# Low-order halves of the routed down-projection weights: moved from the vector engine to a scalar-engine negate plus an accumulating DMA, with the semaphores re-counted

A Trainium2 kernel in raw Bass, reviewed for correctness before it was run.

## The reference

~~~python
import numpy as np
import jax
import jax.numpy as jnp
def _softmax(x, axis=-1):
    return jax.nn.softmax(x, axis=axis)
def _gelu(x):
    return jax.nn.gelu(x, approximate=True)
def _silu(x):
    return jax.nn.silu(x)
def _sigmoid(x):
    return jax.nn.sigmoid(x)
def _layernorm(x, axis=-1, eps=1e-05):
    m = jnp.mean(x, axis=axis, keepdims=True)
    v = jnp.var(x, axis=axis, keepdims=True)
    return (x - m) / jnp.sqrt(v + eps)
def _scatter_add(tgt, idx, src, axis=0):
    return tgt.at[idx].add(src)
def _segment_sum(src, seg, n):
    return jax.ops.segment_sum(src, seg, n)
kernel_name = 'mk_gps_d1_gnn_r16_05cc9f'
def setup_inputs(seed: int=0):
    np.random.seed(seed)
    _w = jnp.asarray
    def _rec_inputs():
        import jax
        import jax.numpy as jnp
        _gk = jax.random.key(seed)
        x = -6.415e-05 + 1 * jax.random.normal(jax.random.fold_in(_gk, 1), (625, 1024), jnp.float32)
        _s = jax.random.randint(jax.random.fold_in(_gk, 2), (10000,), 0, 625, jnp.int32)
        _d = jax.random.randint(jax.random.fold_in(_gk, 3), (10000,), 0, 625, jnp.int32)
        _loop = jnp.arange(625, dtype=jnp.int32)
        src = jnp.concatenate([_s, _d, _loop])
        dst = jnp.concatenate([_d, _s, _loop])
        _o = jnp.argsort(dst, stable=True)
        src = src[_o]
        dst = dst[_o]
        return (x, src, dst)
    x, src, dst = _rec_inputs()
    def _L0_gnn_setup():
        import jax, jax.numpy as jnp
        import numpy as np
        NEG_SLOPE = 0.1
        EPS = 1e-05
        key = jax.random.key(seed)
        k1, k2, k3, k4, k5 = jax.random.split(key, 5)
        N, E, DIN, DOUT = (625, 10000, 1024, 1024)
        x = jax.random.normal(k1, (N, DIN), dtype=jnp.float32)
        W = jax.random.normal(k2, (DIN, DOUT), dtype=jnp.float32) * 0.02
        a = jax.random.normal(k3, (1, 2 * DOUT), dtype=jnp.float32) * 0.02
        src = jax.random.randint(k4, (E,), 0, N, dtype=jnp.int64)
        dst = jax.random.randint(k5, (E,), 0, N, dtype=jnp.int64)
        return {'x': x, 'W': W, 'a': a, 'src': src, 'dst': dst}
    _L0_gnn_all = _L0_gnn_setup()
    _L0_gnn_in = {k: v for k, v in _L0_gnn_all.items() if k in ('W', 'a')}
    del _L0_gnn_all
    def _L0_mix_setup():
        import jax, jax.numpy as jnp
        import numpy as np
        B, N, D, H = (4, 256, 1024, 16)
        HD = D // H
        def _kernel(x):
            return jax.nn.elu(x) + 1.0
        key = jax.random.key(seed)
        k1, k2, k3, k4 = jax.random.split(key, 4)
        x = jax.random.normal(k1, (B, N, D), dtype=jnp.float32)
        w_qkv = jax.random.normal(k2, (3 * D, D), dtype=jnp.float32) * (1.0 / np.sqrt(D))
        w_out = jax.random.normal(k3, (D, D), dtype=jnp.float32) * (1.0 / np.sqrt(D))
        b_out = jax.random.normal(k4, (D,), dtype=jnp.float32) * 0.01
        return {'x': x, 'w_qkv': w_qkv, 'w_out': w_out, 'b_out': b_out}
    _L0_mix_all = _L0_mix_setup()
    _L0_mix_in = {k: v for k, v in _L0_mix_all.items() if k in ('w_qkv', 'w_out', 'b_out')}
    del _L0_mix_all
    def _L0_ffn_setup():
        import jax, jax.numpy as jnp
        import numpy as np
        B, S, H = (4, 128, 1024)
        E, K = (8, 2)
        I_R, I_S = (4 * H, 8 * H)
        CAP_FACTOR = 1.25
        SCALE = 1.0
        key = jax.random.key(seed)
        ks = jax.random.split(key, 9)
        std = 0.02
        return {'x': jax.random.normal(ks[0], (B, S, H), jnp.float32), 'router_w': std * jax.random.normal(ks[1], (E, H), jnp.float32), 'rg': std * jax.random.normal(ks[2], (E, H, I_R), jnp.float32), 'ru': std * jax.random.normal(ks[3], (E, H, I_R), jnp.float32), 'rd': std * jax.random.normal(ks[4], (E, I_R, H), jnp.float32), 'sg': std * jax.random.normal(ks[5], (H, I_S), jnp.float32), 'su': std * jax.random.normal(ks[6], (H, I_S), jnp.float32), 'sd': std * jax.random.normal(ks[7], (I_S, H), jnp.float32)}
    _L0_ffn_all = _L0_ffn_setup()
    _L0_ffn_in = {k: v for k, v in _L0_ffn_all.items() if k in ('router_w', 'rg', 'ru', 'rd', 'sg', 'su', 'sd')}
    del _L0_ffn_all
    return {'x': x, 'src': src, 'dst': dst, 'L0_gnn_W': _L0_gnn_in['W'], 'L0_gnn_a': _L0_gnn_in['a'], 'L0_mix_w_qkv': _L0_mix_in['w_qkv'], 'L0_mix_w_out': _L0_mix_in['w_out'], 'L0_mix_b_out': _L0_mix_in['b_out'], 'L0_ffn_router_w': _L0_ffn_in['router_w'], 'L0_ffn_rg': _L0_ffn_in['rg'], 'L0_ffn_ru': _L0_ffn_in['ru'], 'L0_ffn_rd': _L0_ffn_in['rd'], 'L0_ffn_sg': _L0_ffn_in['sg'], 'L0_ffn_su': _L0_ffn_in['su'], 'L0_ffn_sd': _L0_ffn_in['sd']}
def reference(x, src, dst, L0_gnn_W, L0_gnn_a, L0_mix_w_qkv, L0_mix_w_out, L0_mix_b_out, L0_ffn_router_w, L0_ffn_rg, L0_ffn_ru, L0_ffn_rd, L0_ffn_sg, L0_ffn_su, L0_ffn_sd):
    import jax
    import jax.numpy as jnp
    def _L0_gnn_ref(x, W, a, src, dst):
        import jax, jax.numpy as jnp
        import numpy as np
        NEG_SLOPE = 0.1
        EPS = 1e-05
        N = x.shape[0]
        d = W.shape[1]
        h = x @ W
        a_l, a_r = (a[0, :d], a[0, d:])
        al = h @ a_l
        ar = h @ a_r
        e = jnp.exp(-jax.nn.leaky_relu(al[src] + ar[dst], negative_slope=NEG_SLOPE))
        rowsum = jax.ops.segment_sum(e, src, num_segments=N)
        h_prime = jax.ops.segment_sum(e[:, None] * h[dst], src, num_segments=N)
        h_prime = h_prime / (rowsum[:, None] + EPS)
        return jax.nn.elu(h_prime)
    def _L0_mix_ref(x, w_qkv, w_out, b_out):
        import jax, jax.numpy as jnp
        import numpy as np
        B, N, D, H = (4, 256, 1024, 16)
        HD = D // H
        def _kernel(x):
            return jax.nn.elu(x) + 1.0
        b, n, d = x.shape
        qkv = x @ w_qkv.T
        qkv = qkv.reshape(b, n, 3, H, HD)
        q, k, v = (qkv[:, :, 0], qkv[:, :, 1], qkv[:, :, 2])
        q = _kernel(q)
        k = _kernel(k)
        kv = jnp.einsum('bnhd,bnhm->bhdm', k, v)
        z = 1.0 / (jnp.einsum('bnhd,bhd->bnh', q, k.sum(axis=1)) + 1e-06)
        out = jnp.einsum('bnhd,bhdm,bnh->bnhm', q, kv, z)
        out = out.reshape(b, n, d)
        return out @ w_out.T + b_out
    def _L0_ffn_ref(x, router_w, rg, ru, rd, sg, su, sd):
        import jax, jax.numpy as jnp
        import numpy as np
        B, S, H = (4, 128, 1024)
        E, K = (8, 2)
        I_R, I_S = (4 * H, 8 * H)
        CAP_FACTOR = 1.25
        SCALE = 1.0
        b, s, h = x.shape
        T = b * s
        capacity = max(int(CAP_FACTOR * T / E), 1)
        xf = x.reshape(T, h)
        eps = jnp.finfo(x.dtype).eps
        xn = xf * jax.lax.rsqrt(jnp.mean(xf * xf, axis=-1, keepdims=True) + eps)
        logits = xn @ router_w.T
        probs = jax.nn.softmax(logits, axis=-1)
        topk_p, topk_i = jax.lax.top_k(probs, K)
        rw = topk_p / jnp.sum(topk_p, axis=-1, keepdims=True)
        one_hot = jax.nn.one_hot(topk_i, E, dtype=x.dtype)
        mask = one_hot.sum(1)
        wdense = (one_hot * rw[..., None]).sum(1)
        sel = mask.T.astype(bool)
        order = jnp.argsort(~sel, axis=1, stable=True)
        dispatch = order[:, :capacity]
        count = sel.sum(axis=1)
        valid = (jnp.arange(capacity)[None, :] < count[:, None]).astype(x.dtype)
        xg = xf[dispatch]
        gate = jax.nn.silu(jnp.einsum('ech,ehi->eci', xg, rg))
        up = jnp.einsum('ech,ehi->eci', xg, ru)
        eout = jnp.einsum('eci,eih->ech', gate * up, rd)
        w = jnp.take_along_axis(wdense.T, dispatch, axis=1)
        contrib = eout * (w * valid)[..., None]
        routed = jnp.zeros_like(xf).at[dispatch.reshape(-1)].add(contrib.reshape(-1, h))
        shared = jax.nn.silu(x @ sg) * (x @ su) @ sd
        return shared + SCALE * routed.reshape(b, s, h)
    xn = _layernorm(x, axis=-1)
    x = x + _L0_gnn_ref(xn, L0_gnn_W, L0_gnn_a, src, dst) + _L0_mix_ref(xn[None], L0_mix_w_qkv, L0_mix_w_out, L0_mix_b_out)[0]
    x = x + _L0_ffn_ref(_layernorm(x, axis=-1)[None], L0_ffn_router_w, L0_ffn_rg, L0_ffn_ru, L0_ffn_rd, L0_ffn_sg, L0_ffn_su, L0_ffn_sd)[0]
    return x
_drawn_inputs = setup_inputs
def setup_inputs(seed=0):
    import zlib
    import numpy as np
    out = dict(_drawn_inputs(seed))
    spreads = {}
    factors = {'L0_mix_b_out': 2.704}
    for name, (base, spread) in spreads.items():
        noise = np.random.default_rng([zlib.crc32(name.encode()), seed]).standard_normal(out[name].shape)
        drawn = base * np.exp(spread * noise) if base else spread * noise
        out[name] = jnp.asarray(drawn.astype(out[name].dtype))
    for name, factor in factors.items():
        out[name] = (out[name] * factor).astype(out[name].dtype)
    return out
~~~

## The kernel before

This version passed the check below.

Parts that the change does not touch are left out, as marked.

~~~python
from contextlib import ExitStack
import numpy as np
import concourse.bass as bass
from concourse import mybir
F32 = mybir.dt.float32
F32R = mybir.dt.float32r
BF16 = mybir.dt.bfloat16
F16 = mybir.dt.float16
I32 = mybir.dt.int32
U32 = mybir.dt.uint32
ALU = mybir.AluOpType
ACT = mybir.ActivationFunctionType
AXX = mybir.AxisListType.X
P = 128
N = 625
TP = 125
NT = N // TP
D = 1024
KT = D // P
HALF = 512
E = 8
CAP = int(1.25 * N / E)
GROWS = 112
IR = 4 * D
IS = 8 * D
NE = 20625
U16 = mybir.dt.uint16
EC = NE // P
REST = NE - P * EC
EG = 27
NG = 6
ECP = EG * NG
LOW, HIGH = 16.0, 65536.0
SC = (N + 1) // 2
NP2 = 626
HALVES = ((0, 314), (314, 312))
HEADS = 16
HD = 64
PAIRS = HEADS // 2
EPS = 1e-5
RMS_EPS = float(np.finfo(np.float32).eps)
FMAX = float(np.finfo(np.float32).max)
SLOPE = 0.1
Q = 4
U = 30
TOGETHER = 2
RING = 10
RAW = 3
BLK = 15
STEPS = E * Q
USED0 = RING + 1
ONE = 1
A0, X0, R0 = 0, 2, 6
T_BANK = (A0 + 1, A0)
TB = (5, 6, 7)
GW = 256
G_K, G_V, G_Q, G_OUT = 4, 8, 12, 16
ACT_CHUNKS = (3, 5, 7, 9, 11, 13, 15, 17, 19, 21, 23, 25)
SLOTS = 7
DVE_ONEHOTS = 2 * EG - len(ACT_CHUNKS)
VW = P + 2
FE_Q = 4 * NT
TRIPLES = ((0, 3), (3, 3), (6, 2))
RANK_BANK, TOK_BANK = 0, 1
AGG_BANK = (7, 0, 1, 2)
V_BANK = (3, 4, 1, 2, 0)
KV_BANK = (3, 4, 1)
Q_PARTS = ((0, 1), (2,), (3,), ())
Q_BANK = (7, 2, 0, 3, 4, 1)
ATT_BANK = ((4, 1, 7), (2, 0, 3))
class Order:
    def __init__(self, s, gate, sd, rd, a_bank, s_bank):
        self.s, self.gate, self.sd, self.rd = s, gate, sd, rd
        self.a_bank = a_bank
        self.s_bank = s_bank
        self.s_end = (s + 2, s + 4)
        self.a_end = (gate[0] + 8, gate[1] + 8)
        self.silu_s, self.silu_r = (0, 4) if s < gate[0] else (2, 0)
        self.last_unit = [max(u for u in range(U) if self.source(u)[0] == b) for b in range(BLK)]
    def shared(self, u):
        return self.s <= u < self.s + 4
    def source(self, u):
        def rows(half):
            return lambda t: t[:, half * 1024:(half + 1) * 1024]
        def columns(j):
            return lambda t: t[:].rearrange("p (k n) -> p k n", k=KT)[:, :, j * P:(j + 1) * P]
        if self.shared(u):
            return (self.s + (u - self.s) % 2 * 2) // 2, columns((u - self.s) // 2)
        return u // 2, rows(u % 2)
    def view(self, t, u):
        return t[:].rearrange("p (k n) -> p k n", k=KT) if self.shared(u) else t[:]
def count(e, q, per_step, n):
    return e * (Q * per_step) + (q * per_step + n)
STEP = Order(s=0, gate=(4, 12), sd=20, rd=22, a_bank=(A0, R0), s_bank=(X0, X0 + 2, R0, X0))
LAST = Order(s=24, gate=(0, 8), sd=28, rd=16, a_bank=(A0, X0), s_bank=(X0, X0 + 2, R0, A0))
def build(nc, x, src, dst, W, a, w_qkv, w_out, b_out, router_w, rg, ru, rd, sg, su, sd, out):
    ctx = ExitStack()
    sems = {}
    def sem(name):
        if name not in sems:
            sems[name] = ctx.enter_context(nc.semaphore(name))
        return sems[name]
    cursor = [16512]
    def place(name, shape, dt, at=None):
        size = int(np.prod(shape[1:])) * mybir.dt.size(dt)
        size = (size + 31) // 32 * 32
        off = cursor[0] if at is None else at
        if at is None:
            cursor[0] += size
        return nc.alloc_sbuf_tensor_at(name, shape, dt, offset=off)
    def here():
        return cursor[0]
    resid = place("resid", [TP, NT, D], F32)
    ident = place("ident", [P, P], F32)
# ... lines 115 to 121 left out
    raw_at = here()
    raw = [place(f"raw{r}", [P, 2048], F32) for r in range(RAW)]
    shared_at = here()
    yT_hi = place("yT_hi", [P, KT, NP2], F32R)
# ... lines 126 to 147 left out
    C = place("C", [TP, NT, SC, 2], F32)
# ... lines 149 to 191 left out
    KV = place("KV", [P, PAIRS, VW], F32)
# ... lines 193 to 228 left out
    S = place("S", [TP, NT, E, CAP], BF16, at=conv_at + 4 * 4096)
# ... lines 230 to 244 left out
    PS = [ctx.enter_context(nc.psum_tensor(f"ps{b}", [P, HALF], F32)) for b in range(8)]
    y_rows = nc.dram_tensor("y_rows", [N, D], F32).ap()
    eout_d = nc.dram_tensor("eout_d", [(E + 1) * CAP, D], F32).ap()
# ... lines 248 to 268 left out
    def proj_n(g, t):
        return NT * (g if g < G_Q else g - (G_OUT - G_Q)) + t + 1
    OUT0 = 2 * NT + 4 * (G_OUT + 2 - G_K)
    YT0 = OUT0 + 2 * NT + 4 * 2
    def fill_w(g, i):
        return 2 * NT + 4 * (g - G_K) + i if g < G_OUT + 2 else OUT0 + 2 * NT + 4 * (g - G_OUT - 2) + i
    def fill_banks(n):
        return TB if n < 2 * NT or n >= YT0 else TB[:2]
    def fill_bank(n):
        return PS[fill_banks(n)[n % len(fill_banks(n))]]
    def tokens_part(hi, lo, n, j):
        t, half = divmod(j, 2)
        s = (slice(None), slice(4 * half, 4 * half + 4), slice(t * TP, (t + 1) * TP))
        return hi[s], lo[s], fill_bank(n)[:, 0:4 * TP].rearrange("p (k n) -> p k n", k=4)
    def weights_part(g, i):
        ks = slice(2 * i, 2 * i + 2)
        return (wT_hi[g % 2][:, ks, :], wT_lo[g % 2][:, ks, :],
                fill_bank(fill_w(g, i))[:, 0:2 * GW].rearrange("p (k n) -> p k n", k=2))
    def quarter(g):
        return wl[g // 2][:].rearrange("p (k n) -> p k n", k=KT)[:, :, (g % 2) * GW:(g % 2 + 1) * GW]
    block = ctx.enter_context(nc.Block())
    @block.sync
    def _(sp):
        sp.dma_start(src_i[:, 0:EC], src[0:P * EC].rearrange("(p c) -> p c", p=P)).then_inc(sem("src_in"), 16)
        sp.dma_start(dst_i[:, 0:EC], dst[0:P * EC].rearrange("(p c) -> p c", p=P)).then_inc(sem("dst_in"), 16)
        sp.wait_ge(sem("pad_set"), 2)
        sp.dma_start(src_i[0:REST, EC:ECP], src[P * EC:NE].rearrange("(p c) -> p c", p=REST)).then_inc(sem("src_in"), 16)
        sp.dma_start(dst_i[0:REST, EC:ECP], dst[P * EC:NE].rearrange("(p c) -> p c", p=REST)).then_inc(sem("dst_in"), 16)
        for t in range(NT):
            sp.dma_start(resid[:, t, :], x_t[t]).then_inc(sem("x_in"), 16)
        for n, v in enumerate(loads):
            if n in (2, 3):
                sp.wait_ge(sem("w_lo"), 2 * (n - 1))
            elif n >= 4:
                sp.wait_ge(sem("turned"), fill_w(2 * n - 3, 3) + 1)
            d = wl[n % 2][:].rearrange("p (k n) -> p k n", k=v.shape[1])
            sp.dma_start(d, v).then_inc(sem(f"wl_in{n % 2}"), 16)
        for t in range(NT):
            sp.wait_ge(sem("y_done"), t + 1)
            sp.dma_start(y_rows_t[t], y[:, t, :]).then_inc(sem("y_stored"), 16)
        sp.wait_ge(sem("fe_used"), FE_Q + 2 * PAIRS)
        def step(e, q, order=STEP):
            shared = [sg_v[e * Q + q], su_v[e * Q + q]]
            inner = [v[e, q * 2 + b][:, 4 * i:4 * i + 4, :] for b in range(2) for v in (rg_v, ru_v) for i in range(2)]
            down = [rd_v[e, q][:, 2 * r:2 * r + 2, :] for r in range(4)]
            blocks = (shared + inner + [sd_v[e * Q + q]] + down if order is STEP else
                      inner + down + shared + [sd_v[e * Q + q]])
            for b, v in enumerate(blocks):
                if b >= RAW:
                    sp.wait_ge(sem("lo_done"), count(e, q, U, U + order.last_unit[b - RAW] + 1))
                else:
                    sp.wait_ge(sem("lo_done"), count(e, q, U, STEP.last_unit[b - RAW + BLK] + 1))
                sp.dma_start(raw[b % RAW][:].rearrange("p (k n) -> p k n", k=v.shape[1]),
                             v).then_inc(sem(f"raw_in{b % RAW}"), 16)
        with sp.Fori(0, E - 1) as e:
            for q in range(Q):
                step(e, q)
        for q in range(Q):
            step(E - 1, q, LAST if q == Q - 1 else STEP)
        for t in range(NT):
            sp.wait_ge(sem("sd_added"), count(E - 1, Q - 1, 2 * NT, 2 * t + 2 + ONE))
            sp.dma_start(out_t[t], resid[:, t, :]).then_inc(sem("out_stored"), 16)
        sp.wait_ge(sem("out_stored"), 16 * NT)
    @block.gpsimd
    def _(pool):
        chain = [0]
        def link(ins):
            chain[0] += 1
            ins.then_inc(sem("pool_chain"), 1)
            pool.wait_ge(sem("pool_chain"), chain[0])
        nc.gpsimd.memset(src_i[:, EC:ECP], -2).then_inc(sem("pad_set"), 1)
        nc.gpsimd.memset(dst_i[:, EC:ECP], -2).then_inc(sem("pad_set"), 1)
        nc.gpsimd.iota(iota_h[:], [[1, 640]], base=0, channel_multiplier=0,
                       allow_small_or_imprecise_dtypes=True).then_inc(sem("iota_done"), 1)
        pool.dma_start(a_bc[:], a[0, :].partition_broadcast(TP)).then_inc(sem("a_in"), 16)
        pool.dma_start(rw_in[:], router_w).then_inc(sem("rw_in"), 16)
        link(nc.gpsimd.memset(tok_cur[:], 0))
        nc.gpsimd.memset(pos_u[:], 0).then_inc(sem("pos_clear"), 1)
# ... lines 347 to 362 left out
        nc.gpsimd.memset(rwT[:].bitcast(F32), 0.0).then_inc(sem("const_done"), 1)
        pool.wait_ge(sem("rwT_ps"), 1)
        pool.dma_start(b_bc[:], b_out.partition_broadcast(TP)).then_inc(sem("b_in"), 16)
        pool.wait_ge(sem("b_in"), 16)
        pool.wait_ge(sem("xn_done"), NT)
        for t in range(NT):
            nc.gpsimd.tensor_tensor(resid[:, t, :], resid[:, t, :], b_bc[:], ALU.add).then_inc(sem("biased"), 1)
        pool.wait_ge(sem("agg_ps"), 2 * NT)
        nc.gpsimd.memset(vv[:, :, :, P:VW], 1.0).then_inc(sem("v_ones"), 1)
        pool.wait_ge(sem("y_stored"), 16 * NT)
        link(nc.gpsimd.memset(eout[:], 0.0))
        pool.sem_inc(sem("eout_clear"), 1)
        pool.wait_ge(sem("tok_done"), 1)
        def gather():
            nc.gpsimd.indirect_dma_start(
                out=xg[:], out_offset=None, in_=y_rows,
                in_offset=bass.IndirectOffsetOnAxis(ap=tok_cur[:, 0:1], axis=0)).then_inc(sem("xg_in"), 16)
        link(nc.gpsimd.tensor_copy(tok_cur[0:CAP, :], tok_u[:, 0:1]))
        gather()
        def turn_over(e):
            pool.wait_ge(sem("rd_added"), e * (2 * Q) + 2)
            pool.wait_ge(sem("xgT_ps"), e * 2 + 2)
            pool.sem_inc(sem("turns"), 1)
            nc.gpsimd.tensor_copy(eout_st[:], eout[:]).then_inc(sem("eout_copied"), 1)
            pool.wait_ge(sem("eout_copied"), e + 1)
            pool.sem_inc(sem("turns"), 1)
            nc.gpsimd.memset(eout[:], 0.0).then_inc(sem("eout_clear"), 1)
            pool.dma_start(eout_d[bass.ds(e * CAP, CAP), :], eout_st[:]).then_inc(sem("eout_stored"), 16)
            pool.wait_ge(sem("eout_stored"), e * 16 + 16)
        with pool.Fori(0, E - 1) as e:
            turn_over(e)
            pool.sem_inc(sem("turns"), 1)
            nc.gpsimd.tensor_copy(tok_cur[0:CAP, :], tok_u[:, bass.ds(e + 1, 1)]).then_inc(sem("tok_copied"), 1)
            pool.wait_ge(sem("tok_copied"), e + 1)
            pool.sem_inc(sem("turns"), 1)
            gather()
        turn_over(E - 1)
        pool.wait_ge(sem("rd_added"), 2 * Q * E + 2)
        pool.dma_start(eout_d[E * CAP:(E + 1) * CAP, :], eout[:]).then_inc(sem("eout_stored"), 16)
        pool.wait_ge(sem("eout_stored"), 16 * (E + 1))
        for t in range(NT):
            for c in range(2):
                nc.gpsimd.indirect_dma_start(
                    out=got[c][t][:], out_offset=None, in_=eout_d,
                    in_offset=bass.IndirectOffsetOnAxis(ap=pos_u[:, c, t:t + 1], axis=0)).then_inc(
                        sem(f"g_in{c}_{t}"), 16)
    @block.scalar
    def _(act):
        def count_group(gr, between):
            for i, c in enumerate(ACT_CHUNKS):
                col = gr * EG + c
                slot_free(act, gr, c)
                if i >= 2:
                    act.wait_ge(sem("onehot_act"), gr * len(ACT_CHUNKS) + i - 1)
                elif i == 0 and gr:
                    act.wait_ge(sem("onehot_act"), gr * len(ACT_CHUNKS))
                nc.scalar.activation(sq_s[i % 2][:, 0:314], iota_h[:, 0:314], ACT.Square,
                                     bias=src_n[:, col:col + 1]).then_inc(sem("sq_s"), 1)
                act.wait_ge(sem("sq_s"), gr * len(ACT_CHUNKS) + i + 1)
                nc.scalar.activation(oh_s[slot(gr, c)][:, 0:314], sq_s[i % 2][:, 0:314], ACT.Relu, scale=dig_n[:, col:col + 1],
                                     bias=dig_f[:, col:col + 1]).then_inc(sem("onehot_act"), 1)
                if i == len(ACT_CHUNKS) // 2 and between:
# ... lines 425 to 438 left out
        def first_std():
            act.wait_ge(sem("var_done"), 1)
            nc.scalar.activation(rstd[:].unsqueeze(2), mv[:, :, 1:2], ACT.Sqrt).then_inc(sem("std_done"), 1)
        def split_hi(n, part):
            act.wait_ge(sem("turned"), n + 1)
            nc.scalar.copy(part[0], part[2]).then_inc(sem("turned_hi"), 1)
        def w_part(g, i):
            split_hi(fill_w(g, i), weights_part(g, i))
# ... lines 447 to 478 left out
        for dt in range(NT):
            if dt < 4:
                w_part(G_K + 3, dt)
            act.wait_ge(sem("z_done"), dt + 1)
            nc.scalar.activation(zt[dt % 2][:], zt[dt % 2][:], ACT.Exp, scale=-1.0).then_inc(sem("ez_done"), 1)
        for t in range(NT):
            feature_exp(NT + t, TP, HALF)
# ... lines 486 to 498 left out
        for n in range(2 * PAIRS):
# ... lines 500 to 504 left out
            if n >= 2:
                for part in Q_PARTS[i]:
                    w_part(G_Q + g + 1, part)
        for i in range(4):
            w_part(G_OUT + 1, i)
# ... lines 510 to 525 left out
                nc.scalar.activation(sq[:], y[:, t, :], ACT.Square,
                                     accum_out=rr["ms"][:, t:t + 1]).then_inc(sem("ms_done"), 1)
        def rms_root():
            act.wait_ge(sem("rms_done"), 1)
            nc.scalar.activation(rr["r"][:, 0:NT], rr["ms"][:, 0:NT], ACT.Sqrt).then_inc(sem("rms_sqrt"), 1)
        def logits_out(hf):
            act.wait_ge(sem("lgT_ps"), hf + 1)
            o, w = HALVES[hf]
            nc.scalar.copy(lgT[:, o:o + w], PS[hf][0:2 * E, 0:w]).then_inc(sem("lgT_out"), 1)
        def softmax_exp():
            act.wait_ge(sem("lg_done"), 1)
            nc.scalar.activation(rt["pr"][:], rt["lg"][:], ACT.Exp).then_inc(sem("pr_done"), 1)
        def step(e, q, order=STEP, routing=False):
            def hi(u):
                r, part = order.source(u)
                act.wait_ge(sem(f"raw_in{r % RAW}"), count(e, q, 16 * BLK // RAW, 16 * (r // RAW + 1)))
                act.wait_ge(sem("unit_used"), count(e, q, U, u + 1 - RING + USED0))
                nc.scalar.copy(order.view(c_hi[u % RING], u), part(raw[r % RAW])).then_inc(sem("hi_done"), 1)
            def silu_routed(b):
                act.wait_ge(sem("unit_used"), count(e, q, U, order.a_end[b] + USED0))
                act.wait_ge(sem("h_done"), count(e, q, 2, b + ONE))
                nc.scalar.activation(r_silu[:], PS[order.a_bank[b]][0:CAP, :], ACT.Silu).then_inc(sem("silu_done"), 1)
            def silu_shared(n):
                if n % 2 == 0:
                    act.wait_ge(sem("s_half"), count(e, q, 2, n // 2 + 1))
                else:
                    act.wait_ge(sem("unit_used"), count(e, q, U, order.s_end[n // 2] + USED0))
                act.wait_ge(sem("sh_mult"), count(e, q, 4, max(n - 1, 0) + ONE))
                w = HALVES[n % 2][1]
                nc.scalar.activation(s_silu[n % 2][:, 0:w], PS[order.s_bank[n]][:, 0:w],
                                     ACT.Silu).then_inc(sem("silu_done"), 1)
            def turned_hi(b):
                act.wait_ge(sem("t_done"), count(e, q, 2, b + 1))
                nc.scalar.copy(hT_hi[:, b * 4 * CAP:(b + 1) * 4 * CAP],
                               PS[T_BANK[b]][:, 0:4 * CAP]).then_inc(sem("thi_done"), 1)
            def tokens_hi(half):
                act.wait_ge(sem("xgT_ps"), e * 2 + (half + 1))
                nc.scalar.copy(xgT_hi[:, half * 4 * CAP:(half + 1) * 4 * CAP],
                               PS[A0 + half][:, 0:4 * CAP]).then_inc(sem("xg_hi"), 1)
            if order is LAST:
                for u in range(18):
                    hi(u)
# ... lines 568 to 577 left out
                for n in range(4):
                    silu_shared(n)
                return
            if routing:
                hi(0)
# ... lines 583 to 627 left out
    def _(dve):
# ... lines 629 to 633 left out
        V = nc.vector
# ... lines 635 to 640 left out
        V.tensor_copy(src_f[:], half_i[:]).then_inc(sem("idx"), 1)
        V.tensor_scalar(dig_f[:], odd_i[:], HIGH - LOW, LOW, ALU.mult, ALU.add).then_inc(sem("idx"), 1)
        V.tensor_scalar(src_n[:], half_i[:], -1.0, None, ALU.mult).then_inc(sem("idx"), 1)
        V.tensor_scalar(dig_n[:], odd_i[:], LOW - HIGH, -LOW, ALU.mult, ALU.add).then_inc(sem("indices"), 1)
        dve.wait_ge(sem("iota_done"), 1)
        dve.wait_ge(sem("idx"), 5)
        def add_digits(gr, part):
            if part == 0:
                dve.wait_ge(sem("count_out"), gr * NT + NT)
# ... lines 650 to 653 left out
            else:
                dve.wait_ge(sem("counted"), 2 * gr - 1 + part)
                V.tensor_tensor(C[:, ts], C[:, ts], v, ALU.add).then_inc(sem("counted"), 1)
        def w_lo(g):
            dve.wait_ge(sem("w_hi"), g + 1)
# ... lines 659 to 671 left out
        def stats(*tiles):
            def f():
# ... lines 674 to 681 left out
                if tiles[-1] == NT - 1:
                    dve.wait_ge(sem("aggr"), NT)
                    V.tensor_scalar(mv[:, :, 1:2], mv[:, :, 1:2], EPS, None, ALU.add).then_inc(sem("var_done"), 1)
            return f
        def apply(t):
# ... lines 687 to 707 left out
        V.memset(xnT_lo[:, :, N:NP2].bitcast(F32), 0.0).then_inc(sem("pad"), 1)
        def split_lo(n, part):
            dve.wait_ge(sem("turned_hi"), n + 1)
            V.tensor_tensor(part[1], part[2], part[0].bitcast(F32), ALU.subtract).then_inc(sem("turned_lo"), 1)
        def w_part(g, i):
            split_lo(fill_w(g, i), weights_part(g, i))
# ... lines 714 to 727 left out
        for t in range(NT):
# ... lines 729 to 734 left out
            if t < 4:
                w_part(G_K + 1, t)
        def feature_min(n, ps, parts, cols, scale=None):
            if n >= 2:
                dve.wait_ge(sem("fe_done"), n - 1)
# ... lines 740 to 744 left out
        def feature_map(n, ps, parts, cols, dest):
            dve.wait_ge(sem("fe_done"), n + 1)
            V.scalar_tensor_tensor(out=dest, in0=ps, scalar=0.0, in1=fe[n % 2][0:parts, 0:cols], op0=ALU.max,
                                   op1=ALU.add).then_inc(sem("fe_used"), 1)
        def k_map(half, t, g, between=None):
            dve.wait_ge(sem("proj"), proj_n(G_K + 2 * half + 1, t))
# ... lines 751 to 755 left out
            if t < 4:
                w_part(g, t)
        def albc_copy(part):
            dve.wait_ge(sem("albc_ps"), part + 1)
            cols = slice(0, 4 * TP) if part == 0 else slice(4 * TP, N)
            V.tensor_copy(albc[:, cols], PS[7][0:TP, 0:cols.stop - cols.start]).then_inc(sem("albc_out"), 1)
# ... lines 762 to 785 left out
        dve.wait_ge(sem("rowsum_ps"), 1)
        link(V.tensor_scalar(rinv[:], PS[3][0:TP, 0:NT], EPS, None, ALU.add))
        link(V.reciprocal(rinv[:], rinv[:]))
        dve.wait_ge(sem("biased"), NT)
        for j in range(2 * NT):
# ... lines 791 to 793 left out
            ps = PS[AGG_BANK[j % 4]][0:TP, :]
            feature_min(nf, ps, TP, HALF, scale=rinv[:, t:t + 1])
            r = resid[:, t, half * HALF:(half + 1) * HALF]
            V.tensor_scalar(gscr[j % 2][:], ps, rinv[:, t:t + 1], 0.0, ALU.mult, ALU.max).then_inc(sem("agg_used"), 1)
            dve.wait_ge(sem("agg_used"), j + 1)
            V.tensor_tensor(r, r, gscr[j % 2][:], ALU.add).then_inc(sem("agg_out"), 1)
            dve.wait_ge(sem("agg_out"), j + 1)
            dve.wait_ge(sem("fe_done"), nf + 1)
            V.scalar_tensor_tensor(out=r, in0=fe[nf % 2][0:TP, :], scalar=-1.0, in1=r, op0=ALU.add,
                                   op1=ALU.add).then_inc(sem("fe_used"), 1)
        for g in range(G_V + 1, G_Q + 1):
            for i in range(4):
                w_part(g, i)
        for part in Q_PARTS[0] + Q_PARTS[1]:
            w_part(G_Q + 1, part)
        for b, (j0, cnt) in enumerate(TRIPLES):
            dve.wait_ge(sem("KV_ps"), b + 1)
            ps = PS[KV_BANK[b]][:, 0:cnt * VW].rearrange("p (j c) -> p j c", j=cnt)
            for i in range(2):
                o = slice(i * HD, (i + 1) * HD)
                V.tensor_copy(KV[o, j0:j0 + cnt, o], ps[o, :, o]).then_inc(sem("KV_out"), 1)
                V.tensor_copy(KV[o, j0:j0 + cnt, P + i:P + i + 1], ps[o, :, P:P + 1]).then_inc(sem("KV_out"), 1)
        for n in range(2 * PAIRS):
            j, hf = divmod(n, 2)
            o, w = HALVES[hf]
            dve.wait_ge(sem("q_ps"), n + 1)
            ps = PS[Q_BANK[n % 6]][:, 0:w]
            feature_min(FE_Q + n, ps, P, w)
            feature_map(FE_Q + n, ps, P, w, qT[:, j, o:o + w])
            if n >= 2:
                for part in Q_PARTS[n % 4]:
                    w_part(G_Q + n // 4 + 1, part)
        dve.sem_inc(sem("lo_done"), U)
        for i in range(4):
            w_part(G_OUT + 1, i)
        for t in range(NT + 1):
            if t < NT:
                dve.wait_ge(sem("att_ps"), t + 1)
                banks = [PS[b][0:TP, 0:cnt * VW].rearrange("p (j c) -> p j c", j=cnt)
                         for b, (j0, cnt) in zip(ATT_BANK[t % 2], TRIPLES)]
                for ps, (j0, cnt) in zip(banks, TRIPLES):
                    V.tensor_scalar(dn[:, j0:j0 + cnt, :], ps[:, :, P:VW], 1e-6, None, ALU.add).then_inc(sem("dn"), 1)
                dve.wait_ge(sem("dn"), 3 * (t + 1))
                link(V.reciprocal(dr[:], dn[:]))
                if t >= 2:
                    dve.wait_ge(sem("turned"), OUT0 + 2 * (t - 1))
                for ps, (j0, cnt) in zip(banks, TRIPLES):
                    ins = V.tensor_tensor(
                        att[t % 2][:, j0 * P:(j0 + cnt) * P].rearrange("p (j two m) -> p j two m", j=cnt, two=2),
                        ps[:, :, 0:P].rearrange("p j (two m) -> p j two m", two=2),
                        dr[:, j0:j0 + cnt, :].unsqueeze(3).to_broadcast([TP, cnt, 2, HD]), ALU.mult)
# ... lines 845 to 848 left out
        def residual_add(half, t):
            dve.wait_ge(sem("proj"), proj_n(G_OUT + 2 * half + 1, t))
            r = resid[:, t, half * HALF:(half + 1) * HALF]
            V.tensor_tensor(r, PS[t][0:TP, :], r, ALU.add).then_inc(sem("o_out"), 1)
            dve.wait_ge(sem("o_out"), half * NT + t + 1)
            link(V.bn_stats(st6[:, t, half, :], r))
# ... lines 855 to 867 left out
        for t in range(NT):
            residual_add(1, t)
            link(V.bn_aggr(mv[:, t, :], st6[:, t, :, :]))
            V.tensor_scalar(mv[:, t, 1:2], mv[:, t, 1:2], EPS, None, ALU.add).then_inc(sem("var_done"), 1)
            if t:
                normalize(t - 1)
# ... lines 874 to 876 left out
        T = rt
# ... lines 878 to 880 left out
        def rsqrt_squares():
            dve.wait_ge(sem("ms_done"), NT)
            V.tensor_scalar(rr["ms"][:, 0:NT], rr["ms"][:, 0:NT], 1.0 / D, RMS_EPS, ALU.mult,
                            ALU.add).then_inc(sem("rms_done"), 1)
            dve.wait_ge(sem("rms_sqrt"), 1)
            link(V.reciprocal(rr["r"][:, 0:NT], rr["r"][:, 0:NT]))
        def choose():
# ... lines 888 to 906 left out
            for c, oh in enumerate(("oh1", "oh2")):
                link(V.tensor_tensor(T[oh][:], iota8[:].unsqueeze(1).to_broadcast(bc),
                                     T["if8"][:, :, c:c + 1].to_broadcast(bc), ALU.is_equal))
            V.tensor_tensor(mask[:], T["oh1"][:], T["oh2"][:], ALU.add).then_inc(sem("mask_done"), 1)
            link(V.tensor_tensor(rr["den"][:, 0:NT], T["v8"][:, :, 0], T["v8"][:, :, 1], ALU.add))
            link(V.reciprocal(rr["den"][:, 0:NT], rr["den"][:, 0:NT]))
# ... lines 913 to 922 left out
        def slot_tokens():
            dve.wait_ge(sem("tok_ps"), 1)
            link(V.tensor_copy(slot_tok[:], PS[TOK_BANK][0:CAP, 0:2 * E].rearrange("p (e two) -> p e two", two=2)[:, :, 0]))
            link(V.scalar_tensor_tensor(out=slot_tok[:], in0=PS[TOK_BANK][0:CAP, 0:2 * E].rearrange("p (e two) -> p e two", two=2)[:, :, 1],
                                        scalar=float(TP), in1=slot_tok[:], op0=ALU.mult, op1=ALU.add))
            V.tensor_copy(tok_u[:], slot_tok[:]).then_inc(sem("tok_done"), 1)
        def choice_rows():
# ... lines 930 to 932 left out
            link(V.tensor_scalar(T["slot"][:], T["rank"][:], float(CAP - 1), None, ALU.min))
            link(V.tensor_tensor(T["slot"][:], T["slot"][:], iotaslot[:].unsqueeze(1).to_broadcast(bc), ALU.add))
            for c, (oh, kv_, ps_) in enumerate((("oh1", "k1", "p1"), ("oh2", "k2", "p2"))):
                link(V.tensor_tensor(T["t1"][:], T[oh][:], T["keep"][:], ALU.mult))
                link(V.tensor_reduce(rr[kv_][:, 0:NT], T["t1"][:], AXX, ALU.add))
                link(V.tensor_tensor(T["t2"][:], T[oh][:], T["slot"][:], ALU.mult))
                link(V.tensor_reduce(rr[ps_][:, 0:NT], T["t2"][:], AXX, ALU.add))
                link(V.tensor_copy(pos_u[0:TP, c, 0:NT], rr[ps_][:, 0:NT]))
                link(V.tensor_tensor(rr[kv_][:, 0:NT], rr[kv_][:, 0:NT], rr["den"][:, 0:NT], ALU.mult))
                link(V.tensor_tensor(wts[:, c, 0:NT], rr[kv_][:, 0:NT], T["v8"][:, :, c], ALU.mult))
        dve.wait_ge(sem("turned_lo"), YT0 + 2 * NT)
        V.memset(PS[R0][0:CAP, :], 0.0).then_inc(sem("rd_clear"), 1)
        V.memset(PS[R0 + 1][0:CAP, :], 0.0).then_inc(sem("rd_clear"), 1)
        dve.wait_ge(sem("rd_clear"), 2)
        def routed_add(used, cleared):
            dve.wait_ge(sem("unit_used"), used)
            dve.wait_ge(sem("eout_clear"), cleared)
            for half in range(2):
                r = eout[:, half * HALF:(half + 1) * HALF]
                V.tensor_tensor(r, PS[R0 + half][0:CAP, :], r, ALU.add).then_inc(sem("rd_added"), 1)
        def choices_add(t0, t1):
            for t in range(t0, t1):
                for c in range(2):
                    dve.wait_ge(sem(f"g_in{c}_{t}"), 16)
                    link(V.scalar_tensor_tensor(out=resid[:, t, :], in0=got[c][t][0:TP, :], scalar=wts[:, c, t:t + 1],
                                                in1=resid[:, t, :], op0=ALU.mult, op1=ALU.add))
        def step(e, q, order=STEP, routing=False):
            def lo(u):
                r, part = order.source(u)
                dve.wait_ge(sem("hi_done"), count(e, q, U, u + 1))
                V.tensor_tensor(order.view(c_lo[u % RING], u), part(raw[r % RAW]),
                                order.view(c_hi[u % RING], u).bitcast(F32), ALU.subtract).then_inc(sem("lo_done"), 1)
            def routed_inner(b):
                dve.wait_ge(sem("silu_done"), count(e, q, 6, order.silu_r + b + 1))
                V.tensor_tensor(r_h[b][:], PS[order.a_bank[b] + 1][0:CAP, :], r_silu[:], ALU.mult).then_inc(sem("h_done"), 1)
            def shared_inner(n):
                j, hf = divmod(n, 2)
                o, w = HALVES[hf]
                dve.wait_ge(sem("silu_done"), count(e, q, 6, order.silu_s + n + 1))
                V.tensor_tensor(s_h[hf][:, 0:w], PS[order.s_bank[n] + 1][:, 0:w], s_silu[hf][:, 0:w],
                                ALU.mult).then_inc(sem("sh_mult"), 1)
                dve.wait_ge(sem("sh_mult"), count(e, q, 4, n + 1 + ONE))
                V.tensor_copy(sh_hi[:, j, o:o + w], s_h[hf][:, 0:w]).then_inc(sem("sh_hi_done"), 1)
                dve.wait_ge(sem("sh_hi_done"), count(e, q, 4, n + 1))
                V.tensor_tensor(sh_lo[:, j, o:o + w], s_h[hf][:, 0:w], sh_hi[:, j, o:o + w].bitcast(F32),
                                ALU.subtract).then_inc(sem("sh_ready"), 1)
            def turned_lo(b):
# ... lines 980 to 988 left out
            def shared_add(n):
                t, half = divmod(n, 2)
                r = resid[:, t, half * HALF:(half + 1) * HALF]
                dve.wait_ge(sem("sd_done"), count(e, q, 2 * NT, n + 1))
                V.tensor_tensor(r, PS[X0 + n % 4][0:TP, :], r, ALU.add).then_inc(sem("sd_added"), 1)
            cleared = e + (1 if q == 0 else 2)
            if order is LAST:
                for u in range(10):
                    lo(u)
# ... lines 998 to 1080 left out
    def _(pe):
        MM = nc.tensor.matmul
        TR = nc.tensor.transpose
# ... lines 1084 to 1264 left out
        pe.wait_ge(sem("o_out"), 2 * NT)
        pe.sem_inc(sem("unit_used"), USED0)
        for j in range(2 * NT):
            pe.wait_ge(sem("y_done"), j // 2 + 1)
# ... lines 1269 to 1280 left out
            m = TR(PS[4][0:TP, t * 2 * E:(t + 1) * 2 * E], lgT[:, t * TP:(t + 1) * TP], ident[0:2 * E, 0:2 * E])
        m.then_inc(sem("lg_ps"), 1)
        def ranks():
            pe.wait_ge(sem("mask_done"), 1)
            for t in range(NT):
                for s in range(t + 1):
                    m = MM(PS[RANK_BANK][0:TP, t * E:(t + 1) * E], (tri if s == t else ones_b)[0:TP, 0:TP], mask[:, s, :],
                           start=(s == 0), stop=(s == t))
            m.then_inc(sem("rank_ps"), 1)
        def slot_tokens():
            pe.wait_ge(sem("S_done"), 1)
            for e in range(E):
                for t in range(NT):
                    m = MM(PS[TOK_BANK][0:CAP, 2 * e:2 * e + 2], S[:, t, e, :], tok_b[:, t, :],
                           start=(t == 0), stop=(t == NT - 1))
            m.then_inc(sem("tok_ps"), 1)
        def step(e, q, order=STEP, routing=False):
            def split(u):
                pe.wait_ge(sem("lo_done"), count(e, q, U, U + u + 1))
            def three(out_, l_hi, l_lo, r_hi, r_lo, first, last):
                MM(out_, l_hi, r_hi, start=first, stop=False)
                MM(out_, l_hi, r_lo, start=False, stop=False)
                return MM(out_, l_lo, r_hi, start=False, stop=last)
            def routed_up(b, parts=(0, 1)):
                for i in parts:
                    for k in range(KT):
                        u = order.gate[b] + 4 * i + k // 2
                        if k % 2 == 0:
                            split(u)
                        c = slice((k % 2) * HALF, (k % 2 + 1) * HALF)
                        xs = slice(k * CAP, (k + 1) * CAP)
                        m = three(PS[order.a_bank[b] + i][0:CAP, :], xgT_hi[:, xs], xgT_lo[:, xs],
                                  c_hi[u % RING][:, c], c_lo[u % RING][:, c], k == 0, k == KT - 1)
                        if k % 2:
                            m.then_inc(sem("unit_used"), 1)
            def shared_up(n):
                j, hf = divmod(n, 2)
                o, w = HALVES[hf]
                for i in range(2):
                    u = order.s + 2 * j + i
                    split(u)
                    for k in range(KT):
                        c = slice(k * P, (k + 1) * P)
                        m = three(PS[order.s_bank[n] + i][:, 0:w], c_hi[u % RING][:, c], c_lo[u % RING][:, c],
                                  yT_hi[:, k, o:o + w], yT_lo[:, k, o:o + w], k == 0, k == KT - 1)
                    if hf:
# ... lines 1327 to 1329 left out
            def turn_inner(b):
                for k in range(4):
                    m = TR(PS[T_BANK[b]][:, k * CAP:(k + 1) * CAP], r_h[b][:, k * P:(k + 1) * P],
                           ident[0:CAP, 0:CAP])
                    if b == 1 and k == 0 and order is STEP:
                        m.then_inc(sem("unit_used"), 1)
                m.then_inc(sem("t_done"), 1)
# ... lines 1337 to 1432 left out
_INS = ["x", "src", "dst", "L0_gnn_W", "L0_gnn_a", "L0_mix_w_qkv", "L0_mix_w_out", "L0_mix_b_out",
        "L0_ffn_router_w", "L0_ffn_rg", "L0_ffn_ru", "L0_ffn_rd", "L0_ffn_sg", "L0_ffn_su", "L0_ffn_sd"]
def kernel(**inputs):
# ... lines 1436 to 1441 left out
    for name in _INS:
        v = _np.ascontiguousarray(inputs[name])
        arrays[f"in_{name}"] = v
        args.append(nc.dram_tensor(f"in_{name}", v.shape, _mybir.dt.from_np(v.dtype), kind="ExternalInput").ap())
    res = nc.dram_tensor("out_0", (N, D), _mybir.dt.float32, kind="ExternalOutput").ap()
# ... lines 1447 to 1450 left out
~~~

## The change

Each weight unit is split into a rounded high part `c_hi` and a remainder `c_lo`, and the vector engine used to compute every remainder as `raw - c_hi`. For the eight routed down-projection units of a step, the scalar engine now writes the negated rounded weight into `c_lo`, and a DMA from the Pool queue adds the original weight from DRAM, which leaves the same remainder. This takes 8 of 30 subtractions per step off the vector engine. `lo_done` then counts the 22 remaining units, while `neg_done` and `down_lo` count the two stages of the new path.

~~~diff
--- before.py
+++ after.py
@@ -42,8 +42,10 @@
 FMAX = float(np.finfo(np.float32).max)
 SLOPE = 0.1
 Q = 4
 U = 30
+DOWN = 8
+SPLIT = U - DOWN
 TOGETHER = 2
 RING = 10
 RAW = 3
 BLK = 15
@@ -78,8 +80,12 @@
         self.silu_s, self.silu_r = (0, 4) if s < gate[0] else (2, 0)
         self.last_unit = [max(u for u in range(U) if self.source(u)[0] == b) for b in range(BLK)]
     def shared(self, u):
         return self.s <= u < self.s + 4
+    def down(self, u):
+        return self.rd <= u < self.rd + DOWN
+    def lo_index(self, u):
+        return u if u < self.rd else u - DOWN
     def source(self, u):
         def rows(half):
             return lambda t: t[:, half * 1024:(half + 1) * 1024]
         def columns(j):
@@ -306,19 +312,24 @@
         for t in range(NT):
             sp.wait_ge(sem("y_done"), t + 1)
             sp.dma_start(y_rows_t[t], y[:, t, :]).then_inc(sem("y_stored"), 16)
         sp.wait_ge(sem("fe_used"), FE_Q + 2 * PAIRS)
+        def given_back(e, q, step, order, u):
+            if order.down(u):
+                sp.wait_ge(sem("neg_done"), count(e, q, DOWN, step * DOWN + u - order.rd + 1))
+            else:
+                sp.wait_ge(sem("lo_done"), count(e, q, SPLIT, step * SPLIT + order.lo_index(u) + 1))
         def step(e, q, order=STEP):
             shared = [sg_v[e * Q + q], su_v[e * Q + q]]
             inner = [v[e, q * 2 + b][:, 4 * i:4 * i + 4, :] for b in range(2) for v in (rg_v, ru_v) for i in range(2)]
             down = [rd_v[e, q][:, 2 * r:2 * r + 2, :] for r in range(4)]
             blocks = (shared + inner + [sd_v[e * Q + q]] + down if order is STEP else
                       inner + down + shared + [sd_v[e * Q + q]])
             for b, v in enumerate(blocks):
                 if b >= RAW:
-                    sp.wait_ge(sem("lo_done"), count(e, q, U, U + order.last_unit[b - RAW] + 1))
+                    given_back(e, q, 1, order, order.last_unit[b - RAW])
                 else:
-                    sp.wait_ge(sem("lo_done"), count(e, q, U, STEP.last_unit[b - RAW + BLK] + 1))
+                    given_back(e, q, 0, STEP, STEP.last_unit[b - RAW + BLK])
                 sp.dma_start(raw[b % RAW][:].rearrange("p (k n) -> p k n", k=v.shape[1]),
                              v).then_inc(sem(f"raw_in{b % RAW}"), 16)
         with sp.Fori(0, E - 1) as e:
             for q in range(Q):
@@ -388,16 +399,25 @@
             pool.sem_inc(sem("turns"), 1)
             nc.gpsimd.memset(eout[:], 0.0).then_inc(sem("eout_clear"), 1)
             pool.dma_start(eout_d[bass.ds(e * CAP, CAP), :], eout_st[:]).then_inc(sem("eout_stored"), 16)
             pool.wait_ge(sem("eout_stored"), e * 16 + 16)
+        def add_raw(e, q, order=STEP):
+            for r in range(DOWN):
+                pool.wait_ge(sem("neg_done"), count(e, q, DOWN, DOWN + r + 1))
+                pool.dma_start(c_lo[(order.rd + r) % RING][:], rd_v[e, q][:, r, :],
+                               accum_op=ALU.add).then_inc(sem("down_lo"), 16)
         with pool.Fori(0, E - 1) as e:
             turn_over(e)
             pool.sem_inc(sem("turns"), 1)
             nc.gpsimd.tensor_copy(tok_cur[0:CAP, :], tok_u[:, bass.ds(e + 1, 1)]).then_inc(sem("tok_copied"), 1)
             pool.wait_ge(sem("tok_copied"), e + 1)
             pool.sem_inc(sem("turns"), 1)
             gather()
+            for q in range(Q):
+                add_raw(e, q)
         turn_over(E - 1)
+        for q in range(Q):
+            add_raw(E - 1, q, LAST if q == Q - 1 else STEP)
         pool.wait_ge(sem("rd_added"), 2 * Q * E + 2)
         pool.dma_start(eout_d[E * CAP:(E + 1) * CAP, :], eout[:]).then_inc(sem("eout_stored"), 16)
         pool.wait_ge(sem("eout_stored"), 16 * (E + 1))
         for t in range(NT):
@@ -540,8 +560,11 @@
                 r, part = order.source(u)
                 act.wait_ge(sem(f"raw_in{r % RAW}"), count(e, q, 16 * BLK // RAW, 16 * (r // RAW + 1)))
                 act.wait_ge(sem("unit_used"), count(e, q, U, u + 1 - RING + USED0))
                 nc.scalar.copy(order.view(c_hi[u % RING], u), part(raw[r % RAW])).then_inc(sem("hi_done"), 1)
+                if order.down(u):
+                    nc.scalar.activation(c_lo[u % RING][:], part(raw[r % RAW]), ACT.Copy,
+                                         scale=-1.0).then_inc(sem("neg_done"), 1)
             def silu_routed(b):
                 act.wait_ge(sem("unit_used"), count(e, q, U, order.a_end[b] + USED0))
                 act.wait_ge(sem("h_done"), count(e, q, 2, b + ONE))
                 nc.scalar.activation(r_silu[:], PS[order.a_bank[b]][0:CAP, :], ACT.Silu).then_inc(sem("silu_done"), 1)
@@ -822,9 +845,10 @@
             feature_map(FE_Q + n, ps, P, w, qT[:, j, o:o + w])
             if n >= 2:
                 for part in Q_PARTS[n % 4]:
                     w_part(G_Q + n // 4 + 1, part)
-        dve.sem_inc(sem("lo_done"), U)
+        dve.sem_inc(sem("lo_done"), SPLIT)
+        dve.sem_inc(sem("neg_done"), DOWN)
         for i in range(4):
             w_part(G_OUT + 1, i)
         for t in range(NT + 1):
             if t < NT:
@@ -957,8 +981,10 @@
                     link(V.scalar_tensor_tensor(out=resid[:, t, :], in0=got[c][t][0:TP, :], scalar=wts[:, c, t:t + 1],
                                                 in1=resid[:, t, :], op0=ALU.mult, op1=ALU.add))
         def step(e, q, order=STEP, routing=False):
             def lo(u):
+                if order.down(u):
+                    return
                 r, part = order.source(u)
                 dve.wait_ge(sem("hi_done"), count(e, q, U, u + 1))
                 V.tensor_tensor(order.view(c_lo[u % RING], u), part(raw[r % RAW]),
                                 order.view(c_hi[u % RING], u).bitcast(F32), ALU.subtract).then_inc(sem("lo_done"), 1)
@@ -1295,9 +1321,12 @@
                            start=(t == 0), stop=(t == NT - 1))
             m.then_inc(sem("tok_ps"), 1)
         def step(e, q, order=STEP, routing=False):
             def split(u):
-                pe.wait_ge(sem("lo_done"), count(e, q, U, U + u + 1))
+                if order.down(u):
+                    pe.wait_ge(sem("down_lo"), 16 * count(e, q, DOWN, u - order.rd + 1))
+                else:
+                    pe.wait_ge(sem("lo_done"), count(e, q, SPLIT, SPLIT + order.lo_index(u) + 1))
             def three(out_, l_hi, l_lo, r_hi, r_lo, first, last):
                 MM(out_, l_hi, r_hi, start=first, stop=False)
                 MM(out_, l_hi, r_lo, start=False, stop=False)
                 return MM(out_, l_lo, r_hi, start=False, stop=last)
~~~

## The check

The check is the build for the chip, then a run in the instruction-level simulator with its race detector on. The run must end, and the outputs must be finite and agree with the reference within bounds. The ways it can end:

A. it passes
B. a data race: two accesses to the same memory (SBUF, PSUM or DRAM) that nothing orders, a PSUM bank conflict among them
C. a semaphore race: a wait that different increments can meet, or an increment or clear that is not ordered with a wait and can change what the wait sees
D. deadlock or hang: instructions wait on each other for ever, whether the build finds the cycle, the simulator stops, or the run times out
E. NaN or inf turns up in an output or on the way
F. wrong values: finite, but they differ from the reference by more than the check allows
G. a read of memory that was never written or still holds another tile's data, or an access out of bounds
H. the build refuses the kernel: no space, an operand or instruction that the hardware rules do not allow, or a check of the builder such as low-precision accumulation
I. the chip stops the program with an error

## The review, before the run

**Completion of the accumulating DMAs (`down_lo`), least trusted.** Pool runs `add_raw`: for each `r` it waits for `neg_done`, then issues `pool.dma_start(c_lo[(order.rd + r) % RING][:], ..., accum_op=ALU.add).then_inc(sem("down_lo"), 16)`. It does not wait for DMA `r` before issuing DMA `r + 1`.

PE waits on intermediate values: `pe.wait_ge(sem("down_lo"), 16 * count(e, q, DOWN, u - order.rd + 1))`. In step (0,0) those are 16, 32, ..., 128.

The +16 is sixteen separate +1s from engines that finish independently. The Trainium skill's "DMA: Bandwidth & Descriptors" says two in-flight DMAs sharing one semaphore let the later one fill the earlier one's count. With 15 engines of DMA 0 and one of DMA 1 finished, the value is 16 and PE may read unfinished bytes of the first `c_lo`.

Nothing serialises the DMAs. DMA 1 needs `neg_done` >= 10, which comes from ACT. ACT waits only on `raw_in` and on `unit_used` ten units back, never on `down_lo` of the unit before.

Overlap is also likely in time. Two ACT passes over 1024 columns take about 2.1 us. A 512 KiB DMA costs about 2 us fixed plus more than 1 us of transfer.

The older code avoids this pattern where it is visible. `raw_in{r % RAW}` has one semaphore per slot, `g_in{c}_{t}` has one per gather on this same Pool queue, `eout_stored` is waited on after every store, and `y_stored` is waited on only at its full total.

**`neg_done`.** DVE seeds 8 and ACT adds 8 per step. SP's first three waits in a step are for units 25, 27 and 29 of the previous step, so 4, 6 and 8 at (0,0); the seed meets them. ACT's first increment follows SP's wait for 8, through the load and `raw_in`, so the two incrementing engines are ordered. Pool's first wait is 9. Safe.

**`lo_done`.** The seed is 22 and each step adds 22. `lo_index` maps STEP units 0..21 to themselves. For LAST it maps 0..15 to themselves and 24..29 to 16..21. Safe.

**`raw` reuse.** For a down block, SP waits for `neg_done` of its odd unit. The negate follows the `c_hi` copy on in-order ACT, so both reads are over. Safe.

**`c_lo` reuse.** The negate comes after the same `unit_used` wait that guards `c_hi`, and Pool's add follows `neg_done`. Once the DMA completes, the chain back through PE is sound. Only the completion wait is weak.

**Deadlock.** `add_raw(e, ...)` follows `turn_over(e)`, which needs `rd_added` >= 8e+2 and `xgT_ps` >= 2e+2. The tokens are needed before the gate matmuls. The second gate uses bank `R0`, so the old routed sum must leave it first. Both precede PE's down units of (e,0). `add_raw(e-1, 3)` comes before `turn_over(e)`, so no cycle is visible.

**Indices and layout.** `rd_v[e, q][:, r, :]` matches unit `rd + r`: `rd` is 22 or 16, both even, so block and half agree. Shapes are [128, 1024] on both sides. LAST is passed for the final step on Pool.

**Numerics.** Rounding -raw gives -hi, and adding raw gives raw - hi, as before. No unwritten bytes are read.

**Build.** `c_lo` appears to be float32r while the source is float32, so the DMA both casts and accumulates. The skill allows each on the Pool queue, but the combination is not shown in older code. `16 * count(...)` puts an integer to the left of a loop expression, which the visible older code never does. Both are moderate risks. `down_lo` ends at 16·8·32 = 4096, above `raw_in`'s 2560.

Chances: A 17%, B 8%, C 53%, D 3%, E 1%, F 3%, G 1%, H 13%, I 1%.

Forecast: C.

## The result

The version failed with a semaphore race.

~~~text
SemaphoreRace: PE (I-11444) waits for semaphore $139 down_lo >= 16, which can be met by Pool (I-899) (incremented it to 16) and also by Pool (I-955) (incremented it to 128): on hardware the wait may pass after either.
~~~

## The repair

A later version passed the same check. Against the failing version:

~~~diff
--- before.py
+++ after.py
@@ -398,20 +398,20 @@
             pool.wait_ge(sem("eout_copied"), e + 1)
             pool.sem_inc(sem("turns"), 1)
             nc.gpsimd.memset(eout[:], 0.0).then_inc(sem("eout_clear"), 1)
             pool.dma_start(eout_d[bass.ds(e * CAP, CAP), :], eout_st[:]).then_inc(sem("eout_stored"), 16)
             pool.wait_ge(sem("eout_stored"), e * 16 + 16)
         def add_raw(e, q, order=STEP):
             for r in range(DOWN):
                 pool.wait_ge(sem("neg_done"), count(e, q, DOWN, DOWN + r + 1))
                 pool.dma_start(c_lo[(order.rd + r) % RING][:], rd_v[e, q][:, r, :],
-                               accum_op=ALU.add).then_inc(sem("down_lo"), 16)
-        with pool.Fori(0, E - 1) as e:
+                               accum_op=ALU.add).then_inc(sem(f"down_lo{r}"), 16)
+        for e in range(E - 1):
             turn_over(e)
             pool.sem_inc(sem("turns"), 1)
             nc.gpsimd.tensor_copy(tok_cur[0:CAP, :], tok_u[:, bass.ds(e + 1, 1)]).then_inc(sem("tok_copied"), 1)
             pool.wait_ge(sem("tok_copied"), e + 1)
             pool.sem_inc(sem("turns"), 1)
             gather()
             for q in range(Q):
                 add_raw(e, q)
         turn_over(E - 1)
@@ -1317,19 +1317,19 @@
             pe.wait_ge(sem("S_done"), 1)
             for e in range(E):
                 for t in range(NT):
                     m = MM(PS[TOK_BANK][0:CAP, 2 * e:2 * e + 2], S[:, t, e, :], tok_b[:, t, :],
                            start=(t == 0), stop=(t == NT - 1))
             m.then_inc(sem("tok_ps"), 1)
         def step(e, q, order=STEP, routing=False):
             def split(u):
                 if order.down(u):
-                    pe.wait_ge(sem("down_lo"), 16 * count(e, q, DOWN, u - order.rd + 1))
+                    pe.wait_ge(sem(f"down_lo{u - order.rd}"), count(e, q, 16, 16))
                 else:
                     pe.wait_ge(sem("lo_done"), count(e, q, SPLIT, SPLIT + order.lo_index(u) + 1))
             def three(out_, l_hi, l_lo, r_hi, r_lo, first, last):
                 MM(out_, l_hi, r_hi, start=first, stop=False)
                 MM(out_, l_hi, r_lo, start=False, stop=False)
                 return MM(out_, l_lo, r_hi, start=False, stop=last)
             def routed_up(b, parts=(0, 1)):
                 for i in parts:
                     for k in range(KT):
~~~

## Which parts matter

Each of these was run through the same check:

- only the part of the repair at lines 407 to 408 (from `accum_op=ALU.add).then_inc(sem("down_lo"), 16)`) of the failing version: deadlocked ("DeadlockException: Deadlock detected! / simulate(): machine quiescent with 49 timeline(s) still parked — deadlock: /   core 0 I-11699: parked on DeviceAcquire { device: Engine { engine: PE, component: WAIT_STAGE }, role: OTHER, parts: DeviceParts { mask: 65535, mode: 0 } }")
- only the part of the repair at lines 1326 to 1326 (from `pe.wait_ge(sem("down_lo"), 16 * count(e, q, DOWN, u - order.rd + 1))`) of the failing version: deadlocked ("DeadlockException: Deadlock detected! / simulate(): machine quiescent with 49 timeline(s) still parked — deadlock: /   core 0 I-11444: parked on DeviceAcquire { device: Engine { engine: PE, component: WAIT_STAGE }, role: OTHER, parts: DeviceParts { mask: 65535, mode: 0 } }")

## Why

**Cause.** In `add_raw`, Pool issues eight accumulating DMAs per step, and all of them signal one semaphore: `accum_op=ALU.add).then_inc(sem("down_lo"), 16)`. Before each DMA, Pool waits only on `neg_done`. It never waits for the DMA before it.

PE waits on intermediate totals: `pe.wait_ge(sem("down_lo"), 16 * count(e, q, DOWN, u - order.rd + 1))`. In step (0,0) these are 16, 32, ..., 128. Each is meant to say that one particular `c_lo` slot is finished, but a shared total only says how much has finished altogether.

**How the message arises.** The waits printed in ACT's `hi` and in `add_raw` let all eight adds be outstanding before PE meets its first down wait. ACT gates unit `u` in step (0,0) with `u + 1 - RING + USED0`, which is `u + 2`. The seed of `unit_used` is 11, so unit 29 needs 20 counted uses. Units 0 to 21 of `STEP` lie before `rd=22`, so this gate requires no use of a down unit. Neither this gate nor Pool's wait therefore holds back any of the eight until an earlier one is consumed; the rest of ACT's step is left out of the print, but the message agrees.

The tool names the increment to 16 and the increment to 128. At 16 per DMA, 128 is the eighth increment, so both belong to step (0,0). The next step cannot contribute: its unit 22 needs 30 + 24 = 54 on `unit_used`, which is 43 uses after the seed, well past the 30 of step (0,0).

Since nothing orders the eight completions, any of them could be the one that takes the count to 16. Why the tool paired the first with the eighth rather than another is not shown.

**The repair.** The increment becomes `sem(f"down_lo{r}")` and the wait becomes `pe.wait_ge(sem(f"down_lo{u - order.rd}"), count(e, q, 16, 16))`. Each semaphore now receives one DMA per step. The waits run from 16 in the first step to 7·64 + 3·16 + 16 = 512 in the last.

Two DMAs on one of these semaphores cannot overlap. The next one needs the next step's `neg_done`. ACT gives that only after `unit_used` shows that PE has used every unit of the step before, hence after PE passed that step's waits. The same holds for `LAST`: its first down unit, 16, needs 7 uses into its own step. This removes the ambiguity itself and does not merely silence the check.

**The part runs.** Each side of the rename alone deadlocks. With only the Pool part, PE's wait in `split` is on `down_lo`, while every add now raises a numbered semaphore, so no line increments `down_lo`. With only the PE part, PE waits on numbered semaphores while Pool still raises `down_lo`. `sem(name)` creates a missing name on demand, so the build accepts either mismatch. The messages show PE parked in a wait stage but do not name the semaphore.

**Not settled.** The Pool part also replaces `with pool.Fori(0, E - 1) as e:` by `for e in range(E - 1):`. No run separates this from the rename, so whether it was needed is unknown. By the counts above it plays no part in the reported race, because the race lies within one step. The smaller repair, renaming both sides and keeping `Fori`, was not run.

## On a chip

Harm is possible on a chip; no chip run is shown, and how close PE's waits come to the completions is not known. The Trainium skill's "DMA: Bandwidth & Descriptors" says that up to 16 engines raise the semaphore independently and that two in-flight DMAs sharing one were seen on trn2 to pass a wait with partitions still stale. Here PE could then read a `c_lo` that still holds the negated rounded weight in some partitions.

## The review in hindsight

The forecast and the cause were right. The deciding step was to set "It does not wait for DMA `r` before issuing DMA `r + 1`" beside PE's waits on 16, 32, ..., 128, and then to check whether anything else serialised the adds: "ACT waits only on `raw_in` and on `unit_used` ten units back". The comparison with `raw_in{r % RAW}` and `g_in{c}_{t}` also pointed at the form of the repair.

The example stopped at DMA 0 and DMA 1. The same ACT gate, worked out for unit 29, leaves room for all eight to be outstanding, which agrees with the increment to 128 in the message.

The doubts under "Build" did not come true. The failing version got as far as simulated increments, and the passing version keeps the accumulating DMA into `c_lo`.

## What to carry to other kernels

When work moves from a compute engine to DMAs, do not carry over a running count as it stands. For each wait on an intermediate total, ask how many DMAs on that semaphore can be in flight before the wait passes. If more than one can, give each in-flight slot its own semaphore and check that a slot's next DMA is issued only after its last wait was met. Rename the increment and the wait together: with semaphores created on demand by name, either side alone deadlocked here.
